# A change to a kernel

A Trainium2 kernel in raw Bass. Each change is traced through the code before it is run; then its result is given, and at the end why.

## The inputs

From the reference program:

~~~python
kernel_name = 'mk_rec_standalone_d1_rec_r8_5995a4'
~~~

The reference program's inputs, by name, type and shape:

~~~text
r_x: int32 [512, 39]
L0_rec_emb: float32 [39000, 16]
L0_rec_sen_w1: float32 [39, 39]
L0_rec_sen_b1: float32 [39]
L0_rec_sen_w2: float32 [39, 39]
L0_rec_sen_b2: float32 [39]
L0_rec_Wb1: float32 [16, 16]
L0_rec_Wb2: float32 [16, 16]
L0_rec_mw0: float32 [400, 23712]
L0_rec_mb0: float32 [400]
L0_rec_g0: float32 [400]
L0_rec_be0: float32 [400]
L0_rec_mw1: float32 [400, 400]
L0_rec_mb1: float32 [400]
L0_rec_g1: float32 [400]
L0_rec_be1: float32 [400]
L0_rec_mw2: float32 [400, 400]
L0_rec_mb2: float32 [400]
L0_rec_g2: float32 [400]
L0_rec_be2: float32 [400]
L0_rec_mw3: float32 [1, 400]
L0_rec_mb3: float32 [1]
~~~

## The kernel

This version passes the check below.

~~~python
import numpy as np
import concourse.bass as bass
from concourse import mybir
from contextlib import ExitStack
BATCH, FIELDS, CHANNELS, ROWS_PER_FIELD = 512, 39, 16, 1000
HIDDEN = 400
EPS = 1e-5
P = 128
BT = BATCH // P
SLOTS = P // CHANNELS
BLOCKS = -(-FIELDS // SLOTS)
LAST = BLOCKS - 1
WIDTH = [min(SLOTS, FIELDS - SLOTS * j) for j in range(BLOCKS)]
ROWS = [CHANNELS * w for w in WIDTH]
PAIRS = FIELDS * (FIELDS - 1) // 2
OC = 4
CH = HIDDEN // OC
PICKED = 10
GATHERED = [len([f for f in range(SLOTS * j, SLOTS * j + WIDTH[j]) if f >= PICKED]) for j in range(BLOCKS)]
X_CHUNKS = [(0, 4), (4, 8), (8, 10)]
TR, TT = 125, 8
PARTS = 3
TMAX = 4
PER_STEP = {1: 4, 2: 2, 3: 1, 4: 1}
def branch_steps():
    steps = [("diag", 0, 0), ("rot", 1, 0), ("rot", 1, 1), ("diag", 1, 0)]
    steps += [("rot", 2, k) for k in range(4)] + [("diag", 2, 0)]
    steps += [("rot", 3, k) for k in range(8)] + [("diag", 3, 0)]
    steps += [("rot", 4, k) for k in range(7)] + [("diag", 4, 0)]
    return steps
def step_tiles(kind, J, k):
    w = WIDTH[J]
    if kind == "rot":
        per = PER_STEP[J]
        return [[(SLOTS * I + a, SLOTS * J + (a + r) % w) for a in range(SLOTS)]
                for r in range(per * k, per * k + per) for I in range(J)]
    tiles = [[tuple(sorted((SLOTS * J + a, SLOTS * J + (a + r) % w))) for a in range(w)] for r in (1, 2, 3)]
    if J in (1, 3):
        tiles.append([(SLOTS * b + a, SLOTS * b + a + 4) for b in (J - 1, J) for a in range(4)])
    return tiles
STEPS = branch_steps()
NSTEP = len(STEPS)
TILES = [len(step_tiles(*s)) for s in STEPS]
STEP_ROWS = [ROWS[J] if kind == "diag" else P for kind, J, _ in STEPS]
NB = 2
def section(kind, J):
    return STEPS.index((kind, J, 0))
BESIDE_PE, BESIDE_ACT, BESIDE_DVE = {}, {}, {}
def beside(plan, after, *work):
    plan.setdefault(after, []).append(work)
def place_block(br, J, turn, lag=1):
    beside(BESIDE_PE, turn, "turn", br, J)
    beside(BESIDE_ACT, turn + lag, "turn", br, J)
    beside(BESIDE_PE, turn + lag, "project", br, J)
    beside(BESIDE_ACT, turn + 2 * lag, "project", br, J)
GATE_AFTER = 16
for pair in range(PICKED // 2):
    if pair == SLOTS // 2:
        beside(BESIDE_PE, -1, "turn", 0, 0)
    beside(BESIDE_PE, -1, "pick", pair)
beside(BESIDE_PE, -1, "project", 0, 0)
beside(BESIDE_ACT, -1, "turn", 0, 0)
beside(BESIDE_ACT, -1, "project", 0, 0)
place_block(0, 1, -1, 0)
place_block(0, 2, 1)
place_block(0, 3, 5)
place_block(0, 4, 11)
beside(BESIDE_DVE, GATE_AFTER - 1, "gate", 0)
for stage in range(4):
    beside(BESIDE_PE, GATE_AFTER + stage, "gate", stage)
    if stage < 3:
        beside(BESIDE_ACT, GATE_AFTER + stage + 1, "gate", stage)
for J in range(BLOCKS):
    beside(BESIDE_DVE, GATE_AFTER + 4 + J, "gate", 3, J)
    place_block(1, J, GATE_AFTER + 5 + J)
def walk(work_beside):
    out, n = [(*w,) for w in work_beside.get(-1, [])], 0
    while n < NB * NSTEP:
        count = 1
        while (n + count) % NSTEP and STEPS[(n + count) % NSTEP][:2] == STEPS[n % NSTEP][:2] \
                and n + count - 1 not in work_beside:
            count += 1
        if count > 2 and count % 2:
            count -= 1
        out.append(("run", n, count))
        n += count
        if n - 1 in work_beside:
            out += work_beside[n - 1]
    return out
def over_run(engine, first, count, body):
    if count <= 2:
        for i in range(count):
            body(i, (first + i) % 2)
        return
    with engine.Fori(0, count, 2) as i:
        for h in range(2):
            body(i + h, (first + h) % 2)
def last_diag(n):
    return max([m for m in range(n) if STEPS[m % NSTEP][0] == "diag"], default=-2)
def operand_dmas(kind, J):
    return 1 if kind == "rot" else 7 + 4 * (J in (1, 3))
def operand_count(n):
    return sum(16 * operand_dmas(*STEPS[m % NSTEP][:2]) for m in range(n + 1) if m % 2 == n % 2)
def build(nc, x_in, xt_in, emb_in, sen_w_in, sen_b_in, wb_in, w0_in, w12_in, w3_in, b3_in, affine_in, y_out):
    fp32, fp32r, i32 = mybir.dt.float32, mybir.dt.float32r, mybir.dt.int32
    bf16, fp16 = mybir.dt.bfloat16, mybir.dt.float16
    ALU = mybir.AluOpType
    ACT = mybir.ActivationFunctionType
    AX = mybir.AxisListType
    scratch = nc.dram_tensor("blocks", (NB, BLOCKS, 3 * P, BATCH), fp32, kind="Internal").ap()
    w0_at, off = [], 0
    for br in range(NB):
        for m in range(NSTEP):
            w0_at.append(off)
            off += STEP_ROWS[m] * TILES[m] * HIDDEN
    ctx = ExitStack()
    with ctx:
        def sb(name, shape, dt=fp32):
            return ctx.enter_context(nc.sbuf_tensor(name, shape, dt))
        def sem(name):
            return ctx.enter_context(nc.semaphore(name))
        index = sb("index", [P, BT, FIELDS], i32)
        field_base = sb("field_base", [P, BT, FIELDS], i32)
        table_row = sb("table_row", [P, BT * FIELDS], i32)
        rows_b = sb("rows_b", [P, BT, FIELDS * CHANNELS])
        ident = sb("ident", [P, P])
        sen_w = sb("sen_w", [FIELDS, 2, FIELDS])
        sen_b = sb("sen_b", [FIELDS, 2])
        wb_diag = sb("wb_diag", [P, NB, P])
        w3 = sb("w3", [CH, OC])
        b3 = sb("b3", [1, 1])
        affine = sb("affine", [CH, 9, OC])
        zmax = sb("zmax", [P, BT * FIELDS])
        gate_t = sb("gate_t", [FIELDS, 3, BATCH])
        emb_t = sb("emb_t", [P, 2, BATCH])
        proj_t = sb("proj_t", [P, NB, BLOCKS, BATCH])
        opA = sb("opA", [P, TMAX, BATCH])
        opB = sb("opB", [P, 2, TMAX, BATCH])
        feat = sb("feat", [P, 2, TMAX, BATCH])
        feat_hi = sb("feat_hi", [P, 2, TMAX, BATCH], fp32r)
        feat_lo = sb("feat_lo", [P, 2, TMAX, BATCH], fp32r)
        w_raw = sb("w_raw", [P, 2, TMAX, HIDDEN])
        w_hi = sb("w_hi", [P, 2, TMAX, HIDDEN], fp32r)
        w_lo = sb("w_lo", [P, 2, TMAX, HIDDEN], fp32r)
        h0_b = opB[:, 0, :, 0:HIDDEN]
        x_all = [a.bitcast(i32) for a in (feat[:, 0, :, :], feat[:, 1, :, :], proj_t[:, 1, 0:2, :])]
        x_half = sb("x_half", [P, PICKED, BATCH], fp16)
        w_raw_flat = w_raw[0:TR, :, :, :].rearrange("p s t o -> p (s t o)")
        table = w_raw_flat[:, 0:PICKED * P]
        rest = w_raw_flat[:, PICKED * P:2 * PICKED * P]
        parts = sb("parts", [TR, PICKED, TT, PARTS, CHANNELS], bf16)
        row_of = sb("row_of", [TR, TT], i32)
        row_ofs = sb("row_ofs", [TR, TT])
        onehot = [sb("onehot", [TR, TT, 2, BATCH], bf16)[:, :, :, :],
                  opB[0:TR, :, :, :].rearrange("p s t b -> p (s t b)").bitcast(bf16).rearrange(
                      "p (t h b) -> p t h b", h=2, b=BATCH)]
        by_field = lambda a: a.rearrange("p (f t e) -> p f t e", f=PICKED, t=TT)
        stats = sb("stats", [CH, OC, 6])
        mean_var = sb("mean_var", [CH, OC, 2])
        norm = sb("norm", [CH, 5, OC])
        eps = sb("eps", [CH, 1])
        unused = sb("unused", [CH, 1])
        y_sb = sb("y_sb", [1, BATCH])
        bank = [ctx.enter_context(nc.psum_tensor(f"bank{i}", [P, 512], fp32)) for i in range(8)]
        acc = bank[0:BT]
        emb_ps, proj_ps, gate_ps0, gate_ps1 = [bank[4], bank[6]], bank[5], bank[6], bank[7]
        index_in = sem("index_in")
        index_made = sem("index_made")
        gathered = [sem(f"gathered{j}") for j in range(BLOCKS)]
        xt_in_sem = [sem(f"xt_in{q}") for q in range(len(X_CHUNKS))]
        table_in = sem("table_in")
        row_of_made = sem("row_of_made")
        row_ofs_ready = sem("row_ofs_ready")
        x_half_ready = sem("x_half_ready")
        part_ready = sem("part_ready")
        rest_ready = sem("rest_ready")
        parts_ready = sem("parts_ready")
        onehot_ready = sem("onehot_ready")
        onehot_used = sem("onehot_used")
        picked = sem("picked")
        const_in = sem("const_in")
        wb_zero = sem("wb_zero")
        ident_made = sem("ident_made")
        eps_made = sem("eps_made")
        acc_done = sem("acc_done")
        embt_ps_ready = sem("embt_ps_ready")
        embt_ready = sem("embt_ready")
        proj_ps_ready = sem("proj_ps_ready")
        proj_ready = sem("proj_ready")
        v_stored = [sem(f"v_stored{j}") for j in range(BLOCKS)]
        p_stored = [sem(f"p_stored{j}") for j in range(BLOCKS)]
        w_in = [sem(f"w_in{s}") for s in range(2)]
        op_in = [sem(f"op_in{s}") for s in range(2)]
        feat_ready = sem("feat_ready")
        feat_hi_ready = sem("feat_hi_ready")
        feat_lo_ready = sem("feat_lo_ready")
        w_hi_ready = sem("w_hi_ready")
        w_lo_ready = sem("w_lo_ready")
        step_done = sem("step_done")
        z_ready = sem("z_ready")
        gate_ps_ready = sem("gate_ps_ready")
        gate_ready = sem("gate_ready")
        gated = sem("gated")
        h0_copied = sem("h0_copied")
        h_ready = sem("h_ready")
        dve_chain = sem("dve_chain")
        var_ready = sem("var_ready")
        root_ready = sem("root_ready")
        norm_ready = sem("norm_ready")
        act_hi_ready = sem("act_hi_ready")
        act_lo_ready = sem("act_lo_ready")
        act_ready = sem("act_ready")
        last_lo_ready = sem("last_lo_ready")
        y_ps_ready = sem("y_ps_ready")
        y_ready = sem("y_ready")
        y_stored = sem("y_stored")
        block = ctx.enter_context(nc.Block())
        @block.sync
        def _(sp):
            sp.dma_start(index[:, :, :], x_in.rearrange("(t p) f -> p t f", p=P)).then_inc(index_in, 16)
            def indices(q):
                a, b = X_CHUNKS[q]
                sp.dma_start(x_all[q][:, 0:b - a, :], xt_in[a:b, :].partition_broadcast(P)).then_inc(xt_in_sem[q], 16)
            indices(0)
            sp.dma_start(table.rearrange("p (f x) -> p f x", f=PICKED),
                         emb_in[0:PICKED * ROWS_PER_FIELD, :].rearrange(
                             "(f p t) e -> p f (t e)", f=PICKED, t=TT)).then_inc(table_in, 16)
            indices(1)
            indices(2)
            sp.wait_ge(wb_zero, 1)
            for br in range(NB):
                for a in range(SLOTS):
                    c = CHANNELS * a
                    sp.dma_start(wb_diag[c:c + CHANNELS, br, c:c + CHANNELS], wb_in[br, :, :]).then_inc(const_in, 16)
            sp.dma_start(sen_w[:, :, :], sen_w_in.rearrange("l k o -> k l o")).then_inc(const_in, 16)
            sp.dma_start(sen_b[:, :], sen_b_in).then_inc(const_in, 16)
            sp.dma_start(w3[:, :], w3_in).then_inc(const_in, 16)
            sp.dma_start(b3[:, :], b3_in).then_inc(const_in, 16)
            sp.dma_start(affine[:, :, :], affine_in).then_inc(const_in, 16)
            def weights(n, first, s, i):
                m = first % NSTEP
                size = STEP_ROWS[m] * TILES[m] * HIDDEN
                src = w0_in[bass.ds(w0_at[first] + i * size, size)].rearrange(
                    "(p x) -> p x", p=STEP_ROWS[m])
                dst = w_raw[0:STEP_ROWS[m], s, 0:TILES[m], :].rearrange("p t o -> p (t o)")
                sp.dma_start(dst, src).then_inc(w_in[s], 16)
            def slices(br, J, row, rows, count, step):
                a = scratch[br, J, bass.ds(row, rows), :]
                return bass.AP(a.tensor, a.offset, [a.ap[0], [step * BATCH, count], a.ap[-1]],
                               runtime_checks=a.runtime_checks)
            def operands(br, kind, J, k, s):
                if kind == "rot":
                    per = PER_STEP[J]
                    sp.dma_start(opB[:, s, 0:per, :], slices(br, J, k * (per * CHANNELS), P, per, CHANNELS)).then_inc(op_in[s], 16)
                    return
                R = ROWS[J]
                sp.dma_start(opB[0:R, s, 0:3, :], slices(br, J, R + CHANNELS, R, 3, CHANNELS)).then_inc(op_in[s], 16)
                for t, r in enumerate((1, 2, 3)):
                    c = CHANNELS * r
                    sp.dma_start(opA[0:R - c, t, :], scratch[br, J, 2 * R:3 * R - c, :]).then_inc(op_in[s], 16)
                    sp.dma_start(opA[R - c:R, t, :], scratch[br, J, R - c:R, :]).then_inc(op_in[s], 16)
                if J in (1, 3):
                    H = P // 2
                    for u, b in enumerate((J - 1, J)):
                        sp.dma_start(opA[H * u:H * u + H, 3, :], scratch[br, b, 2 * P:2 * P + H, :]).then_inc(op_in[s], 16)
                        sp.dma_start(opB[H * u:H * u + H, s, 3, :], scratch[br, b, H:P, :]).then_inc(op_in[s], 16)
            sp.wait_ge(parts_ready, 1)
            for _, n0, count in walk({}):
                br, m0 = divmod(n0, NSTEP)
                kind, J, k0 = STEPS[m0]
                def body(i, s):
                    if n0 >= 2:
                        sp.wait_ge(w_lo_ready, n0 + i - 1)
                    elif not isinstance(i, int) or n0 + i >= 2:
                        sp.wait_ge(w_lo_ready, n0 + i - 1)
                    weights(n0 + i, n0, s, i)
                    if kind == "diag" and last_diag(n0) == n0 - 1:
                        sp.wait_ge(feat_ready, n0)
                    elif n0 >= 2 or (isinstance(i, int) and n0 + i >= 2):
                        sp.wait_ge(feat_ready, n0 + i - 1)
                    sp.wait_ge(v_stored[J], 16 * (br + 1))
                    if kind == "diag":
                        sp.wait_ge(p_stored[J], 16 * (br + 1))
                    operands(br, kind, J, k0 + i, s)
                over_run(sp, n0, count, body)
            for layer in range(2):
                n = NB * NSTEP + layer
                sp.wait_ge(w_lo_ready, n - 1)
                sp.dma_start(w_raw[0:CH, n % 2, :, :], w12_in[:, OC * layer:OC * (layer + 1), :]).then_inc(w_in[n % 2], 16)
            sp.wait_ge(y_ready, 1)
            sp.dma_start(y_out, y_sb[:, :]).then_inc(y_stored, 16)
            sp.wait_ge(y_stored, 16)
        @block.gpsimd
        def _(pool):
            pool.iota(field_base[:, :, :], pattern=[[0, BT], [ROWS_PER_FIELD, FIELDS]], base=0,
                      channel_multiplier=0).then_inc(index_made, 1)
            pool.iota(row_of[:, :], pattern=[[1, TT]], base=0, channel_multiplier=TT).then_inc(row_of_made, 1)
            pool.wait_ge(ident_made, 1)
            pool.affine_select(out=ident[:, :], in_=ident[:, :], compare_op=ALU.not_equal, fill=1.0, base=0,
                               pattern=[[-1, P]], channel_multiplier=1).then_inc(ident_made, 1)
            pool.wait_ge(index_in, 16)
            pool.wait_ge(index_made, 1)
            pool.tensor_tensor(table_row[:, :].rearrange("p (f t) -> p t f", t=BT), index[:, :, :],
                               field_base[:, :, :], ALU.add).then_inc(index_made, 1)
            pool.wait_ge(index_made, 2)
            for j in range(BLOCKS):
                for f in range(max(SLOTS * j, PICKED), SLOTS * j + WIDTH[j]):
                    for t in range(BT):
                        pool.indirect_dma_start(
                            rows_b[:, t, CHANNELS * f:CHANNELS * (f + 1)], None, emb_in,
                            bass.IndirectOffsetOnAxis(ap=table_row[:, BT * f + t:BT * f + t + 1], axis=0),
                        ).then_inc(gathered[j], 16)
            for layer in range(2):
                for c in range(OC - 1):
                    pool.wait_ge(act_ready, OC * layer + c + 1)
                    pool.tensor_tensor(feat_lo[0:CH, layer, c, :], feat[0:CH, layer, c, :],
                                       feat_hi[0:CH, layer, c, :].bitcast(fp32), ALU.subtract).then_inc(act_lo_ready, 1)
                if layer == 0:
                    n = NB * NSTEP + 1
                    pool.wait_ge(w_hi_ready, n + 1)
                    pool.tensor_tensor(w_lo[0:CH, n % 2, :, :], w_raw[0:CH, n % 2, :, :],
                                       w_hi[0:CH, n % 2, :, :].bitcast(fp32), ALU.subtract).then_inc(w_lo_ready, 1)
        @block.scalar
        def _(act):
            def turn(br, J):
                m, R = br * BLOCKS + J, ROWS[J]
                act.wait_ge(embt_ps_ready, m + 1)
                if m >= 2:
                    o = m - 2
                    act.wait_ge(v_stored[o % BLOCKS], 16 * (o // BLOCKS + 1))
                    act.wait_ge(proj_ps_ready, o + 1)
                act.activation(emb_t[0:R, m % 2, :], emb_ps[m % 2][0:R, :], ACT.Copy).then_inc(embt_ready, 1)
                act.wait_ge(embt_ready, m + 1)
                act.dma_start(scratch[br, J, 0:2 * R, :].rearrange("(u r) b -> r u b", u=2),
                              emb_t[0:R, m % 2:m % 2 + 1, :].to_broadcast([R, 2, BATCH])).then_inc(v_stored[J], 16)
            def project(br, J):
                m, R = br * BLOCKS + J, ROWS[J]
                act.wait_ge(proj_ps_ready, m + 1)
                act.activation(proj_t[0:R, br, J, :], proj_ps[0:R, :], ACT.Copy).then_inc(proj_ready, 1)
                act.wait_ge(proj_ready, m + 1)
                act.dma_start(scratch[br, J, 2 * R:3 * R, :], proj_t[0:R, br, J, :]).then_inc(p_stored[J], 16)
            def gate(stage):
                act.wait_ge(gate_ps_ready, stage + 1)
                if stage == 0:
                    act.activation(gate_t[:, 0, :], gate_ps0[0:FIELDS, :], ACT.Copy).then_inc(gate_ready, 1)
                elif stage == 1:
                    act.activation(gate_t[:, 1, :], gate_ps1[0:FIELDS, :], ACT.Relu, bias=sen_b[:, 0:1]).then_inc(gate_ready, 1)
                elif stage == 2:
                    act.activation(gate_t[:, 2, :], gate_ps0[0:FIELDS, :], ACT.Relu, bias=sen_b[:, 1:2]).then_inc(gate_ready, 1)
            act.wait_ge(row_of_made, 1)
            act.activation(row_ofs[:, :], row_of[:, :], ACT.Copy).then_inc(row_ofs_ready, 1)
            def indices(q):
                act.wait_ge(xt_in_sem[q], 16)
                a, b = X_CHUNKS[q]
                act.activation(x_half[:, a:b, :], x_all[q][:, 0:b - a, :], ACT.Copy).then_inc(x_half_ready, 1)
            indices(0)
            act.wait_ge(table_in, 16)
            act.activation(parts[:, :, :, 0, :], by_field(table), ACT.Copy).then_inc(part_ready, 1)
            act.wait_ge(rest_ready, 1)
            act.activation(parts[:, :, :, 1, :], by_field(rest), ACT.Copy).then_inc(part_ready, 1)
            indices(1)
            indices(2)
            act.wait_ge(const_in, 16 * (NB * SLOTS + 5))
            beside_steps = {"turn": turn, "project": project, "gate": gate}
            for what, *args in walk(BESIDE_ACT):
                if what != "run":
                    beside_steps[what](*args)
                else:
                    n0, count = args
                    T, R = TILES[n0 % NSTEP], STEP_ROWS[n0 % NSTEP]
                    def body(i, s):
                        act.wait_ge(w_in[s], w_arrived(n0, i, s))
                        if n0 >= 2 or (isinstance(i, int) and n0 + i >= 2):
                            act.wait_ge(step_done, n0 + i - 1)
                        act.activation(w_hi[0:R, s, 0:T, :], w_raw[0:R, s, 0:T, :], ACT.Copy).then_inc(w_hi_ready, 1)
                        act.wait_ge(feat_ready, n0 + i + 1)
                        act.activation(feat_hi[0:R, s, 0:T, :], feat[0:R, s, 0:T, :], ACT.Copy).then_inc(feat_hi_ready, 1)
                    over_run(act, n0, count, body)
            def hidden_weights(layer):
                n = NB * NSTEP + layer
                act.wait_ge(w_in[n % 2], 16 * (n // 2 + 1))
                act.activation(w_hi[0:CH, n % 2, :, :], w_raw[0:CH, n % 2, :, :], ACT.Copy).then_inc(w_hi_ready, 1)
            act.wait_ge(step_done, NB * NSTEP - 1)
            hidden_weights(0)
            act.wait_ge(eps_made, 1)
            act.activation(unused[:, :], eps[:, :], ACT.Sqrt)
            for t in range(BT):
                act.wait_ge(acc_done, t + 1)
                act.activation(h0_b[:, t, :], acc[t][:, 0:HIDDEN], ACT.Copy).then_inc(h0_copied, 1)
            for layer in range(3):
                src = bank[4:8] if layer % 2 == 0 else bank[0:4]
                def root(c):
                    act.wait_ge(var_ready, OC * layer + c + 1)
                    if layer >= 1:
                        act.wait_ge(norm_ready, OC * (layer - 1) + c + 1)
                    act.activation(norm[:, 0, c:c + 1], mean_var[:, c, 1:2], ACT.Sqrt, bias=eps[:, :]).then_inc(root_ready, 1)
                root(0)
                for c in range(OC):
                    act.wait_ge(norm_ready, OC * layer + c + 1)
                    if layer < 2:
                        act.activation(feat_hi[0:CH, layer, c, :], src[c][0:CH, :], ACT.Relu,
                                       bias=norm[:, 4, c:c + 1], scale=norm[:, 1, c:c + 1]).then_inc(act_hi_ready, 1)
                        if c + 1 < OC:
                            root(c + 1)
                    act.activation(feat[0:CH, layer % 2, c, :], src[c][0:CH, :], ACT.Relu,
                                   bias=norm[:, 4, c:c + 1], scale=norm[:, 1, c:c + 1]).then_inc(act_ready, 1)
                    if layer == 2 and c + 1 < OC:
                        root(c + 1)
                if layer == 0:
                    hidden_weights(1)
            act.wait_ge(y_ps_ready, 1)
            act.activation(y_sb[:, :], bank[0][0:1, :], ACT.Identity, bias=b3[:, 0:1]).then_inc(y_ready, 1)
        @block.vector
        def _(dve):
            dve.memset(wb_diag[:, :, :], 0.0).then_inc(wb_zero, 1)
            dve.memset(ident[:, :], 0.0).then_inc(ident_made, 1)
            dve.memset(eps[:, :], EPS).then_inc(eps_made, 1)
            def compare(pair):
                if pair >= 2:
                    dve.wait_ge(onehot_used, pair - 1)
                for t in range(TT):
                    last = dve.tensor_scalar(onehot[pair % 2][:, t, :, :], x_half[0:TR, 2 * pair:2 * pair + 2, :],
                                             row_ofs[:, t:t + 1], None, ALU.is_equal)
                last.then_inc(onehot_ready, 1)
            def collect(first, count, pairs):
                dve.wait_ge(onehot_used, pairs)
                for t in range(BT):
                    dve.tensor_reduce(
                        rows_b[:, t, CHANNELS * first:CHANNELS * (first + count)].rearrange("p (f e) -> p f e", e=CHANNELS),
                        acc[t][:, PARTS * CHANNELS * first:PARTS * CHANNELS * (first + count)].rearrange(
                            "p (f q e) -> p f e q", q=PARTS, e=CHANNELS),
                        AX.X, ALU.add).then_inc(picked, 1)
            dve.wait_ge(row_ofs_ready, 1)
            dve.wait_ge(x_half_ready, 1)
            compare(0)
            dve.wait_ge(part_ready, 1)
            dve.tensor_tensor(by_field(rest), by_field(table), parts[:, :, :, 0, :], ALU.subtract).then_inc(rest_ready, 1)
            dve.wait_ge(part_ready, 2)
            dve.tensor_tensor(parts[:, :, :, 2, :], by_field(rest), parts[:, :, :, 1, :], ALU.subtract).then_inc(parts_ready, 1)
            compare(1)
            dve.wait_ge(x_half_ready, 2)
            compare(2)
            compare(3)
            dve.wait_ge(x_half_ready, 3)
            compare(4)
            collect(0, SLOTS, SLOTS // 2)
            collect(SLOTS, PICKED - SLOTS, PICKED // 2)
            def gate(stage, j=None):
                if stage == 0:
                    for j in range(1, BLOCKS):
                        dve.wait_ge(gathered[j], 16 * BT * GATHERED[j])
                    dve.tensor_reduce(zmax[:, :], rows_b[:, :, :].rearrange("p t (f e) -> p (t f) e", e=CHANNELS),
                                      AX.X, ALU.max).then_inc(z_ready, 1)
                if stage == 3:
                    dve.wait_ge(gate_ps_ready, 4)
                    dve.wait_ge(embt_ps_ready, BLOCKS)
                    w = WIDTH[j]
                    rows = rows_b[:, :, P * j:P * j + ROWS[j]].rearrange("p t (f e) -> p t f e", e=CHANNELS)
                    a = gate_ps1[:, 0:BT * FIELDS].rearrange("p (t f) -> p t f", t=BT)
                    a = a[:, :, SLOTS * j:SLOTS * j + w].unsqueeze(3).to_broadcast([P, BT, w, CHANNELS])
                    dve.tensor_tensor(rows, rows, a, ALU.mult).then_inc(gated, 1)
            def product(br, kind, J, n, s, T, R):
                dst = feat[0:R, s, 0:T, :]
                if kind == "diag":
                    a, b = opA[0:R, 0:T, :], opB[0:R, s, 0:T, :]
                elif J == 1:
                    a = proj_t[:, br, 0:1, :].to_broadcast([P, T, BATCH])
                    b = opB[:, s, 0:T, :]
                elif J == 2:
                    dst = dst.rearrange("p (r i) b -> p r i b", i=2)
                    a = proj_t[:, br, 0:2, :].unsqueeze(1).to_broadcast([P, 2, 2, BATCH])
                    b = opB[:, s, 0:2, :].unsqueeze(2).to_broadcast([P, 2, 2, BATCH])
                else:
                    a = proj_t[:, br, 0:J, :]
                    b = opB[:, s, 0:1, :].to_broadcast([P, T, BATCH])
                dve.tensor_tensor(dst, a, b, ALU.mult).then_inc(feat_ready, 1)
            for what, *args in walk(BESIDE_DVE):
                if what != "run":
                    gate(*args)
                    continue
                n0, count = args
                br, m0 = divmod(n0, NSTEP)
                kind, J, _ = STEPS[m0]
                T, R = TILES[m0], STEP_ROWS[m0]
                if kind == "rot":
                    dve.wait_ge(proj_ready, br * BLOCKS + J)
                def body(i, s):
                    def low_weights():
                        dve.wait_ge(w_hi_ready, n0 + i + 1)
                        dve.tensor_tensor(w_lo[0:R, s, 0:T, :], w_raw[0:R, s, 0:T, :],
                                          w_hi[0:R, s, 0:T, :].bitcast(fp32), ALU.subtract).then_inc(w_lo_ready, 1)
                    if n0 == 0:
                        low_weights()
                    dve.wait_ge(op_in[s], op_arrived(n0, i, s))
                    product(br, kind, J, n0 + i, s, T, R)
                    if n0 > 0:
                        low_weights()
                    dve.wait_ge(feat_hi_ready, n0 + i + 1)
                    dve.tensor_tensor(feat_lo[0:R, s, 0:T, :], feat[0:R, s, 0:T, :],
                                      feat_hi[0:R, s, 0:T, :].bitcast(fp32), ALU.subtract).then_inc(feat_lo_ready, 1)
                over_run(dve, n0, count, body)
            chain = [0]
            def link(ins):
                chain[0] += 1
                ins.then_inc(dve_chain, 1)
                dve.wait_ge(dve_chain, chain[0])
            dve.wait_ge(const_in, 16 * (NB * SLOTS + 5))
            n = NB * NSTEP
            dve.wait_ge(w_hi_ready, n + 1)
            dve.tensor_tensor(w_lo[0:CH, n % 2, :, :], w_raw[0:CH, n % 2, :, :],
                              w_hi[0:CH, n % 2, :, :].bitcast(fp32), ALU.subtract).then_inc(w_lo_ready, 1)
            for layer in range(3):
                src = bank[4:8] if layer % 2 == 0 else bank[0:4]
                def statistics(c):
                    dve.wait_ge(h_ready, OC * layer + c + 1)
                    link(dve.bn_stats(stats[:, c, :], src[c][0:CH, :]))
                    if layer >= 1:
                        dve.wait_ge(root_ready, OC * (layer - 1) + c + 1)
                    dve.bn_aggr(mean_var[:, c, :], stats[:, c, :]).then_inc(var_ready, 1)
                def scale_and_shift(c):
                    col = lambda q: norm[:, q, c:c + 1]
                    bias, gain, beta = (affine[:, 3 * layer + q, c:c + 1] for q in range(3))
                    dve.wait_ge(var_ready, OC * layer + c + 1)
                    if layer >= 1:
                        dve.wait_ge(act_ready, OC * (layer - 1) + c + 1)
                    link(dve.tensor_tensor(col(2), mean_var[:, c, 0:1], bias, ALU.add))
                    dve.tensor_tensor(col(3), bias, col(2), ALU.subtract).then_inc(dve_chain, 1)
                    chain[0] += 1
                    dve.wait_ge(root_ready, OC * layer + c + 1)
                    link(dve.reciprocal(col(0), col(0)))
                    link(dve.tensor_tensor(col(1), gain, col(0), ALU.mult))
                    dve.scalar_tensor_tensor(out=col(4), in0=col(3), scalar=col(1), in1=beta, op0=ALU.mult,
                                             op1=ALU.add).then_inc(norm_ready, 1)
                for c in range(OC):
                    statistics(c)
                    scale_and_shift(c)
                if layer < 2:
                    dve.wait_ge(act_ready, OC * (layer + 1))
                    dve.tensor_tensor(feat_lo[0:CH, layer, OC - 1, :], feat[0:CH, layer, OC - 1, :],
                                      feat_hi[0:CH, layer, OC - 1, :].bitcast(fp32), ALU.subtract).then_inc(last_lo_ready, 1)
        @block.tensor
        def _(pe):
            def turn(br, J):
                m, R = br * BLOCKS + J, ROWS[J]
                if br == 0 and SLOTS * J < PICKED:
                    pe.wait_ge(picked, BT * (J + 1))
                if br == 0 and GATHERED[J]:
                    pe.wait_ge(gathered[J], 16 * BT * GATHERED[J])
                if br == 1:
                    pe.wait_ge(gated, J + 1)
                if m >= 2:
                    pe.wait_ge(embt_ready, m - 1)
                for t in range(BT):
                    last = pe.transpose(emb_ps[m % 2][0:R, t * P:(t + 1) * P],
                                        rows_b[:, t, P * J:P * J + R], ident[:, :])
                last.then_inc(embt_ps_ready, 1)
            def project(br, J):
                m, R = br * BLOCKS + J, ROWS[J]
                pe.wait_ge(embt_ready, m + 1)
                if m >= 1:
                    pe.wait_ge(proj_ready, m)
                if m == 0:
                    pe.wait_ge(const_in, 16 * (NB * SLOTS + 5))
                pe.matmul(proj_ps[0:R, :], wb_diag[0:R, br, 0:R], emb_t[0:R, m % 2, :],
                          start=True, stop=True).then_inc(proj_ps_ready, 1)
            def gate(stage):
                if stage == 0:
                    pe.wait_ge(z_ready, 1)
                    for t in range(BT):
                        last = pe.transpose(gate_ps0[0:FIELDS, t * P:(t + 1) * P],
                                            zmax[:, t * FIELDS:(t + 1) * FIELDS], ident[:, :])
                elif stage < 3:
                    pe.wait_ge(gate_ready, stage)
                    dst = (gate_ps0, gate_ps1)[stage % 2]
                    last = pe.matmul(dst[0:FIELDS, :], sen_w[:, stage - 1, :], gate_t[:, stage - 1, :],
                                     start=True, stop=True)
                else:
                    pe.wait_ge(gate_ready, 3)
                    for t in range(BT):
                        last = pe.transpose(gate_ps1[:, t * FIELDS:(t + 1) * FIELDS],
                                            gate_t[:, 2, t * P:(t + 1) * P], ident[0:FIELDS, 0:FIELDS])
                last.then_inc(gate_ps_ready, 1)
            def pick(pair):
                if pair == 0:
                    pe.wait_ge(parts_ready, 1)
                pe.wait_ge(onehot_ready, pair + 1)
                for h in range(2):
                    f = 2 * pair + h
                    for b in range(BT):
                        for t in range(TT):
                            last = pe.matmul(acc[b][:, f * PARTS * CHANNELS:(f + 1) * PARTS * CHANNELS],
                                             onehot[pair % 2][:, t, h, b * P:(b + 1) * P],
                                             parts[:, f, t, :, :].rearrange("p q e -> p (q e)"),
                                             start=(t == 0), stop=(t == TT - 1))
                last.then_inc(onehot_used, 1)
            pe.wait_ge(ident_made, 2)
            beside_steps = {"turn": turn, "project": project, "gate": gate, "pick": pick}
            for what, *args in walk(BESIDE_PE):
                if what != "run":
                    beside_steps[what](*args)
                else:
                    n0, count = args
                    T, R = TILES[n0 % NSTEP], STEP_ROWS[n0 % NSTEP]
                    if n0 == NB * NSTEP - 1:
                        break
                    def body(i, s):
                        pe.wait_ge(w_lo_ready, n0 + i + 1)
                        pe.wait_ge(feat_lo_ready, n0 + i + 1)
                        for q in range(T):
                            for t in range(BT):
                                hi = feat_hi[0:R, s, q, t * P:(t + 1) * P]
                                lo = feat_lo[0:R, s, q, t * P:(t + 1) * P]
                                out = acc[t][:, 0:HIDDEN]
                                first = n0 == 0 and q == 0
                                pe.matmul(out, hi, w_hi[0:R, s, q, :], start=first, stop=False)
                                pe.matmul(out, hi, w_lo[0:R, s, q, :], start=False, stop=False)
                                last = pe.matmul(out, lo, w_hi[0:R, s, q, :], start=False, stop=False)
                        last.then_inc(step_done, 1)
                    over_run(pe, n0, count, body)
            def turn_sums(t):
                pe.wait_ge(h0_copied, t + 1)
                for c in range(OC):
                    last = pe.transpose(bank[4 + c][0:CH, t * P:(t + 1) * P], h0_b[:, t, c * CH:(c + 1) * CH], ident[:, :])
                    if t == BT - 1:
                        last.then_inc(h_ready, 1)
            n = NB * NSTEP - 1
            T, R, s = TILES[n % NSTEP], STEP_ROWS[n % NSTEP], n % 2
            pe.wait_ge(w_lo_ready, n + 1)
            pe.wait_ge(feat_lo_ready, n + 1)
            for t in range(BT):
                for q in range(T):
                    hi = feat_hi[0:R, s, q, t * P:(t + 1) * P]
                    lo = feat_lo[0:R, s, q, t * P:(t + 1) * P]
                    out = acc[t][:, 0:HIDDEN]
                    pe.matmul(out, hi, w_hi[0:R, s, q, :], start=False, stop=False)
                    pe.matmul(out, hi, w_lo[0:R, s, q, :], start=False, stop=False)
                    last = pe.matmul(out, lo, w_hi[0:R, s, q, :], start=False, stop=q == T - 1)
                last.then_inc(acc_done, 1)
                if t >= 1:
                    turn_sums(t - 1)
            turn_sums(BT - 1)
            for layer in range(2):
                dst = bank[0:4] if layer % 2 == 0 else bank[4:8]
                def product(k, c, weights, inputs, start=False, stop=False):
                    return pe.matmul(dst[c][0:CH, :], weights[0:CH, layer, k, c * CH:(c + 1) * CH],
                                     inputs[0:CH, layer, k, :], start=start, stop=stop)
                pe.wait_ge(w_lo_ready, NB * NSTEP + layer + 1)
                for k in range(OC // 2):
                    pe.wait_ge(act_hi_ready, OC * layer + k + 1)
                    for c in range(OC):
                        product(k, c, w_hi, feat_hi, start=(k == 0))
                        product(k, c, w_lo, feat_hi)
                for k in range(OC // 2):
                    pe.wait_ge(act_lo_ready, (OC - 1) * layer + k + 1)
                    for c in range(OC):
                        product(k, c, w_hi, feat_lo)
                for c in range(OC):
                    for k in range(OC // 2, OC):
                        if c == 0:
                            pe.wait_ge(act_hi_ready, OC * layer + k + 1)
                        product(k, c, w_hi, feat_hi)
                        product(k, c, w_lo, feat_hi)
                    for k in range(OC // 2, OC):
                        if c == 0 and k < OC - 1:
                            pe.wait_ge(act_lo_ready, (OC - 1) * layer + k + 1)
                        elif c == 0:
                            pe.wait_ge(last_lo_ready, layer + 1)
                        last = product(k, c, w_hi, feat_lo, stop=(k == OC - 1))
                    last.then_inc(h_ready, 1)
            for k in range(OC):
                pe.wait_ge(act_ready, 2 * OC + k + 1)
                last = pe.matmul(bank[0][0:1, :], w3[:, k:k + 1], feat[0:CH, 0, k, :],
                                 start=(k == 0), stop=(k == OC - 1))
            last.then_inc(y_ps_ready, 1)
def w_arrived(n0, i, s):
    if isinstance(i, int):
        return 16 * ((n0 + i) // 2 + 1)
    h = (s - n0) % 2
    return 16 * ((n0 + h) // 2 + 1) + 8 * (i - h)
def op_arrived(n0, i, s):
    if isinstance(i, int):
        return operand_count(n0 + i)
    h = (s - n0) % 2
    kind, J, _ = STEPS[n0 % NSTEP]
    return operand_count(n0 + h) + 8 * operand_dmas(kind, J) * (i - h)
def pair_column(i, j):
    return i * (2 * FIELDS - i - 1) // 2 + (j - i - 1)
def weight_layout():
    out = []
    for br in range(NB):
        for s in STEPS:
            cols = np.array([[br * PAIRS + pair_column(i, j) for i, j in tile] for tile in step_tiles(*s)])
            cols = cols[:, :, None] * CHANNELS + np.arange(CHANNELS)
            out.append(cols.reshape(len(cols), -1).T)
    return out
def kernel(**inputs):
    import concourse.bacc as bacc
    from concourse.bass_utils import run_bass_kernel_spmd
    get = lambda name: np.asarray(inputs["L0_rec_" + name])
    w0t = get("mw0").T
    arrays = {
        "x": np.asarray(inputs["r_x"]),
        "xt": np.asarray(inputs["r_x"]).T[0:PICKED * SLOTS],
        "emb": get("emb"),
        "sen_w": np.stack([get("sen_w1").T, get("sen_w2").T]),
        "sen_b": np.stack([get("sen_b1"), get("sen_b2")], axis=1),
        "wb": np.stack([get("Wb1").T, get("Wb2").T]),
        "w0": np.concatenate([w0t[cols].reshape(-1) for cols in weight_layout()]),
        "w12": np.concatenate([get(n).T.reshape(OC, CH, HIDDEN).transpose(1, 0, 2) for n in ("mw1", "mw2")], axis=1),
        "w3": get("mw3").reshape(OC, CH).T,
        "b3": get("mb3").reshape(1, 1),
        "affine": np.stack([get(f"{n}{l}").reshape(OC, CH).T for l in range(3) for n in ("mb", "g", "be")], axis=1),
    }
    arrays = {f"in_{k}": np.ascontiguousarray(v) for k, v in arrays.items()}
    nc = bacc.Bacc("TRN2", target_bir_lowering=False, num_devices=1)
    args = [nc.dram_tensor(k, v.shape, mybir.dt.from_np(v.dtype), kind="ExternalInput").ap() for k, v in arrays.items()]
    y = nc.dram_tensor("out_y", (1, BATCH), mybir.dt.float32, kind="ExternalOutput").ap()
    build(nc, *args, y)
    r = run_bass_kernel_spmd(nc, [arrays], core_ids=[0])
    return r.results[0]["out_y"].reshape(BATCH, 1)
~~~

## The check

Each version is built for the chip and then run in the instruction-level simulator with its race detector on. The run must end, and the outputs must be finite and agree with the reference within bounds. A version can fail by a data race, a semaphore race, a deadlock, NaN or inf, wrong values, a read of memory that it has not written, or a refusal by the build. The simulator fills memory that was never written with NaN and refuses most reads of bytes that still belong to an earlier tile. The race detector takes semaphore waits and drains, with what follows from them, as order. Queue order serves between TensorE's matmuls and transposes, except in the row-tile case below; on another engine it does not order a compute instruction's write after an earlier compute instruction's read, whatever the distance. It also counts as data races, when nothing orders them, two engines on one PSUM bank and 32-partition quadrant, reads included; two matmuls from different row tiles of one tiling mode into one bank and quadrant; and two Pool instructions in which different Q7 cores both read or both write the same 16 partitions, the cores being counted from each operand's start partition. A wait on an engine's compute instruction covers its earlier compute instructions. Most reads of SBUF or PSUM bytes last written under another tensor's name are refused, padding included.

## Change 1, to the kernel above

~~~diff
--- before.py
+++ after.py
@@ -100,7 +100,7 @@
 def operand_dmas(kind, J):
     return 1 if kind == "rot" else 7 + 4 * (J in (1, 3))
 def operand_count(n):
-    return sum(16 * operand_dmas(*STEPS[m % NSTEP][:2]) for m in range(n + 1) if m % 2 == n % 2)
+    return sum(16 * (3 if m == 0 else operand_dmas(*STEPS[m % NSTEP][:2])) for m in range(n + 1) if m % 2 == n % 2)
 def build(nc, x_in, xt_in, emb_in, sen_w_in, sen_b_in, wb_in, w0_in, w12_in, w3_in, b3_in, affine_in, y_out):
     fp32, fp32r, i32 = mybir.dt.float32, mybir.dt.float32r, mybir.dt.int32
     bf16, fp16 = mybir.dt.bfloat16, mybir.dt.float16
@@ -191,6 +191,10 @@
         p_stored = [sem(f"p_stored{j}") for j in range(BLOCKS)]
         w_in = [sem(f"w_in{s}") for s in range(2)]
         op_in = [sem(f"op_in{s}") for s in range(2)]
+        first_in = [sem(f"first_in{t}") for t in range(TILES[0] - 1)]
+        first_feat_ready = sem("first_feat_ready")
+        first_hi_ready = sem("first_hi_ready")
+        first_lo_ready = sem("first_lo_ready")
         feat_ready = sem("feat_ready")
         feat_hi_ready = sem("feat_hi_ready")
         feat_lo_ready = sem("feat_lo_ready")
@@ -248,6 +252,10 @@
                 a = scratch[br, J, bass.ds(row, rows), :]
                 return bass.AP(a.tensor, a.offset, [a.ap[0], [step * BATCH, count], a.ap[-1]],
                                runtime_checks=a.runtime_checks)
+            def first_operands(br, J, t, r, signal):
+                R, c = ROWS[J], CHANNELS * r
+                sp.dma_start(opA[0:R - c, t, :], scratch[br, J, 2 * R:3 * R - c, :]).then_inc(signal, 16)
+                sp.dma_start(opA[R - c:R, t, :], scratch[br, J, R - c:R, :]).then_inc(signal, 16)
             def operands(br, kind, J, k, s):
                 if kind == "rot":
                     per = PER_STEP[J]
@@ -256,24 +264,31 @@
                 R = ROWS[J]
                 sp.dma_start(opB[0:R, s, 0:3, :], slices(br, J, R + CHANNELS, R, 3, CHANNELS)).then_inc(op_in[s], 16)
                 for t, r in enumerate((1, 2, 3)):
-                    c = CHANNELS * r
-                    sp.dma_start(opA[0:R - c, t, :], scratch[br, J, 2 * R:3 * R - c, :]).then_inc(op_in[s], 16)
-                    sp.dma_start(opA[R - c:R, t, :], scratch[br, J, R - c:R, :]).then_inc(op_in[s], 16)
+                    first_operands(br, J, t, r, op_in[s])
                 if J in (1, 3):
                     H = P // 2
                     for u, b in enumerate((J - 1, J)):
                         sp.dma_start(opA[H * u:H * u + H, 3, :], scratch[br, b, 2 * P:2 * P + H, :]).then_inc(op_in[s], 16)
                         sp.dma_start(opB[H * u:H * u + H, s, 3, :], scratch[br, b, H:P, :]).then_inc(op_in[s], 16)
             sp.wait_ge(parts_ready, 1)
+            weights(0, 0, 0, 0)
+            weights(1, 1, 1, 0)
+            sp.wait_ge(v_stored[0], 16)
+            for t in range(TILES[0]):
+                signal = first_in[t] if t < TILES[0] - 1 else op_in[0]
+                sp.dma_start(opB[:, 0, t, :], scratch[0, 0, P + CHANNELS * (t + 1):2 * P + CHANNELS * (t + 1), :]).then_inc(signal, 16)
+                if t == 0:
+                    sp.wait_ge(p_stored[0], 16)
+                first_operands(0, 0, t, t + 1, signal)
             for _, n0, count in walk({}):
+                if n0 == 0:
+                    continue
                 br, m0 = divmod(n0, NSTEP)
                 kind, J, k0 = STEPS[m0]
                 def body(i, s):
-                    if n0 >= 2:
+                    if not (isinstance(i, int) and n0 + i == 1):
                         sp.wait_ge(w_lo_ready, n0 + i - 1)
-                    elif not isinstance(i, int) or n0 + i >= 2:
-                        sp.wait_ge(w_lo_ready, n0 + i - 1)
-                    weights(n0 + i, n0, s, i)
+                        weights(n0 + i, n0, s, i)
                     if kind == "diag" and last_diag(n0) == n0 - 1:
                         sp.wait_ge(feat_ready, n0)
                     elif n0 >= 2 or (isinstance(i, int) and n0 + i >= 2):
@@ -362,6 +377,14 @@
             indices(2)
             act.wait_ge(const_in, 16 * (NB * SLOTS + 5))
             beside_steps = {"turn": turn, "project": project, "gate": gate}
+            def first_step():
+                act.wait_ge(w_in[0], 16)
+                act.activation(w_hi[:, 0, 0:TILES[0], :], w_raw[:, 0, 0:TILES[0], :], ACT.Copy).then_inc(w_hi_ready, 1)
+                for t in range(TILES[0]):
+                    last = t == TILES[0] - 1
+                    act.wait_ge(*((feat_ready, 1) if last else (first_feat_ready, t + 1)))
+                    act.activation(feat_hi[:, 0, t, :], feat[:, 0, t, :], ACT.Copy).then_inc(
+                        feat_hi_ready if last else first_hi_ready, 1)
             for what, *args in walk(BESIDE_ACT):
                 if what != "run":
                     beside_steps[what](*args)
@@ -369,6 +392,9 @@
                     n0, count = args
                     T, R = TILES[n0 % NSTEP], STEP_ROWS[n0 % NSTEP]
                     def body(i, s):
+                        if n0 == 0:
+                            first_step()
+                            return
                         act.wait_ge(w_in[s], w_arrived(n0, i, s))
                         if n0 >= 2 or (isinstance(i, int) and n0 + i >= 2):
                             act.wait_ge(step_done, n0 + i - 1)
@@ -474,6 +500,21 @@
                     a = proj_t[:, br, 0:J, :]
                     b = opB[:, s, 0:1, :].to_broadcast([P, T, BATCH])
                 dve.tensor_tensor(dst, a, b, ALU.mult).then_inc(feat_ready, 1)
+            def first_step():
+                dve.wait_ge(w_hi_ready, 1)
+                dve.tensor_tensor(w_lo[:, 0, 0:TILES[0], :], w_raw[:, 0, 0:TILES[0], :],
+                                  w_hi[:, 0, 0:TILES[0], :].bitcast(fp32), ALU.subtract).then_inc(w_lo_ready, 1)
+                for t in range(TILES[0] + 1):
+                    last = t == TILES[0] - 1
+                    if t < TILES[0]:
+                        dve.wait_ge(*((op_in[0], operand_count(0)) if last else (first_in[t], 16 * 3)))
+                        dve.tensor_tensor(feat[:, 0, t, :], opA[:, t, :], opB[:, 0, t, :], ALU.mult).then_inc(
+                            feat_ready if last else first_feat_ready, 1)
+                    if t >= 1:
+                        u, last = t - 1, t == TILES[0]
+                        dve.wait_ge(*((feat_hi_ready, 1) if last else (first_hi_ready, u + 1)))
+                        dve.tensor_tensor(feat_lo[:, 0, u, :], feat[:, 0, u, :], feat_hi[:, 0, u, :].bitcast(fp32),
+                                          ALU.subtract).then_inc(feat_lo_ready if last else first_lo_ready, 1)
             for what, *args in walk(BESIDE_DVE):
                 if what != "run":
                     gate(*args)
@@ -490,11 +531,11 @@
                         dve.tensor_tensor(w_lo[0:R, s, 0:T, :], w_raw[0:R, s, 0:T, :],
                                           w_hi[0:R, s, 0:T, :].bitcast(fp32), ALU.subtract).then_inc(w_lo_ready, 1)
                     if n0 == 0:
-                        low_weights()
+                        first_step()
+                        return
                     dve.wait_ge(op_in[s], op_arrived(n0, i, s))
                     product(br, kind, J, n0 + i, s, T, R)
-                    if n0 > 0:
-                        low_weights()
+                    low_weights()
                     dve.wait_ge(feat_hi_ready, n0 + i + 1)
                     dve.tensor_tensor(feat_lo[0:R, s, 0:T, :], feat[0:R, s, 0:T, :],
                                       feat_hi[0:R, s, 0:T, :].bitcast(fp32), ALU.subtract).then_inc(feat_lo_ready, 1)
@@ -605,8 +646,11 @@
                         break
                     def body(i, s):
                         pe.wait_ge(w_lo_ready, n0 + i + 1)
-                        pe.wait_ge(feat_lo_ready, n0 + i + 1)
+                        if n0 > 0:
+                            pe.wait_ge(feat_lo_ready, n0 + i + 1)
                         for q in range(T):
+                            if n0 == 0:
+                                pe.wait_ge(*((feat_lo_ready, 1) if q == T - 1 else (first_lo_ready, q + 1)))
                             for t in range(BT):
                                 hi = feat_hi[0:R, s, q, t * P:(t + 1) * P]
                                 lo = feat_lo[0:R, s, q, t * P:(t + 1) * P]
~~~

### Trace

1. Diff inventory, in order.
- `operand_count`: step 0 now counts 3 DMAs instead of 7, for the `op_in` targets.
- Five new semaphores: `first_in[0..1]`, `first_feat_ready`, `first_hi_ready`, `first_lo_ready`.
- SP: `first_operands` holds the two `opA` DMAs of one rotation. `operands` calls it for diagonal steps.
- SP: step 0 is unrolled. `weights(0..)` and `weights(1..)` are issued, then `opB[:, 0, t, :]` and `opA[:, t, :]` per tile. The walk skips `n0 == 0`, and step 1 skips its weights.
- ACT: `first_step` copies `w_hi` slot 0 once and `feat_hi[:, 0, t, :]` per tile.
- DVE: `first_step` makes `w_lo`, then per tile `feat` and `feat_lo`. Later steps always call `low_weights` after the product.
- PE: for `n0 == 0` the `feat_lo` wait becomes a wait per `q`.

2. Shapes. `STEPS[0]` is `("diag", 0, 0)`, so w = 8, ROWS[0] = 128, and `J in (1, 3)` is false. TILES[0] = 3, hence `first_in` has 2 entries. NSTEP = 1+2+1+4+1+8+1+7+1 = 26. The first runs of `walk({})` are (0, 1), (1, 2), (3, 1). Step 26, the branch 1 diagonal, has n0 = 26 and takes the general path.

3. Are the `op_in[0]` totals right? Tile 2 signals `op_in[0]` with one `opB` DMA and two `opA` DMAs: 48. `operand_count(0)` = 16*3 = 48. Tiles 0 and 1 each put 3*16 = 48 on their own `first_in[t]`, and DVE waits for `16 * 3`. Step 2 adds one rot DMA: `operand_count(2)` = 48+16 = 64, which matches. Step 26 still counts 7, and `operands` issues 1+6 = 7. The counts hold, and each in-flight tile has its own semaphore.

4. Weights. `weights(0, 0, 0, 0)` and `weights(1, 1, 1, 0)` follow `sp.wait_ge(parts_ready, 1)`. The `w_raw` bytes held `table` and `rest`. DVE's last read of `rest` raises `parts_ready` after `part_ready` 2, which covers both ACT reads. TILES[1] = 4 tiles fit slot 1. In the walk, n = 1 skips weights, and n = 2 waits `w_lo_ready` 1 before refilling slot 0. No weights are sent twice: `w_in[1]` gets 16 for step 1.

5. May `opB` be overwritten after `v_stored[0]` alone? `onehot[1]` aliases `opB`, last read by pick 3. The plan places `turn(0, 0)` before pick 4 and after pick 3. The PE transposes raise `embt_ps_ready`, ACT waits on it, and then stores with `v_stored[0]`. Picks 1 and 3 are therefore finished, and the DVE comparisons that fed them too. The overwrite is ordered.

6. What does each `opB` DMA read from `scratch`, and who wrote it? `turn` writes `scratch[br, J, 0:2 * R, :]`, rows 0 to 255, and signals `v_stored[0]`. `project` writes `scratch[br, J, 2 * R:3 * R, :]`, rows 256 to 383, and signals `p_stored[0]`.
The new source is `scratch[0, 0, P + CHANNELS * (t + 1):2 * P + CHANNELS * (t + 1), :]`.
- t = 0: rows 144 to 271.
- t = 1: rows 160 to 287.
- t = 2: rows 176 to 303.
These match the old `slices(br, J, R + CHANNELS, R, 3, CHANNELS)`, whose rows are 144+p+16t. The addresses are right, but every one runs past row 255 into the projected rows: 256 to 271 for t = 0.

7. Which wait precedes the t = 0 read? SP has `sp.wait_ge(v_stored[0], 16)`, then the `opB` DMA, and only then `if t == 0: sp.wait_ge(p_stored[0], 16)`. The old path waited `p_stored[J]` for `kind == "diag"` before any operand DMA. The read of rows 256 to 271 now has only `v_stored[0]` before it.

8. Could something else order it? The projection store is issued by ACT after `proj_ready`, later than the store that signals `v_stored[0]`. Nothing SP waits on earlier (`wb_zero`, `parts_ready`, `v_stored[0]`) follows the projection store. `parts_ready` comes from DVE well before the turn. The two DMAs sit on different queues, SP's and ACT's. The Trainium skill's page on DMA says only the completion semaphore orders a DMA that reads what another wrote. The later `p_stored[0]` wait holds back following instructions, not a DMA already issued. So the read of scratch rows 256 to 271 and the projection's write of them are unordered. The values land in `opB[112:128, 0, 0, :]`, used in the wrap-around products of rotation 1. Read early, they would be never-written DRAM.

9. Tiles 1 and 2 are issued after the `p_stored[0]` wait, so rows up to 303 are covered. `opA` for t = 0 reads rows 256 to 367 and 112 to 127, also after the wait.

10. DVE and ACT exchange for step 0. DVE: product 0, product 1, low 0, product 2, low 1, low 2. ACT: waits `first_feat_ready` 1, 2, then `feat_ready` 1, and raises `first_hi_ready` 1, 2, then `feat_hi_ready` 1. DVE waits `first_hi_ready` 1 for u = 0, 2 for u = 1, then `feat_hi_ready` 1. No cycle appears. `feat[:, 0]` held index rows read by ACT under `x_half_ready` 1, which DVE waited on. All operands are SBUF fp32 or fp32r, with both inputs starting at partition 0.

11. PE step 0: q = 0 and 1 wait `first_lo_ready` 1 and 2, and q = 2 waits `feat_lo_ready` 1. The first `start=True` matmuls into banks 0 to 3 follow DVE's `collect`, since `w_lo_ready` is a later DVE instruction. SP's step 3 rewrites `opA` after `feat_ready` 2, past all three tile products.

12. Weighing. Counts, aliases and engine exchanges hold. One fault stands: the t = 0 `opB` DMA reads projected rows before the wait on `p_stored[0]`. Missing order exists on every schedule, so the race detector should report it. NaN from unwritten scratch is the timing-dependent second symptom. The forecast is a data race in DRAM on `scratch`, between SP's first `opB` load and ACT's first projection store.

Verdict before the run: it fails with a data race (chance of passing: 4 in 100).

### Result

The version produced NaN or inf.

~~~text
NonfiniteError: blocks has 8192 nan elements, 12.5%
~~~

## Trying a fix

Steps 6 to 8 found this fault. The message's `blocks` is `scratch`; 8192 elements are 16 rows, 256 to 271, of 512, and 12.5% of the 128-row `opB` load for t = 0. `p_stored[0]` must be awaited before that load.

~~~diff
--- before.py
+++ after.py
@@ -275,9 +275,8 @@
             weights(1, 1, 1, 0)
             sp.wait_ge(v_stored[0], 16)
+            sp.wait_ge(p_stored[0], 16)
             for t in range(TILES[0]):
                 signal = first_in[t] if t < TILES[0] - 1 else op_in[0]
                 sp.dma_start(opB[:, 0, t, :], scratch[0, 0, P + CHANNELS * (t + 1):2 * P + CHANNELS * (t + 1), :]).then_inc(signal, 16)
-                if t == 0:
-                    sp.wait_ge(p_stored[0], 16)
                 first_operands(0, 0, t, t + 1, signal)
             for _, n0, count in walk({}):
~~~

Both stores of block 0 are complete before SP issues any tile's operand load, so rows 144 to 303 are all written and ordered. No DMA is added, so the counts of 48 stay. The projection needs `const_in`, `picked` and other work before step 0, none of which waits on these loads, so no deadlock appears. Weights still leave early and the tiles keep their own signals. A second, hidden race in the tile exchange is the remaining, small risk. Chance of passing: 94 in 100.

The patched version passed the check.

The run confirms that the patched version passes as a whole; it was not run on a chip, and no run tested the change's other hunks alone. The patch cures the fault. It gives up the overlap of the t = 0 `opB` load with the projection. Splitting that load would keep most of it: rows 144 to 255 before the `p_stored[0]` wait and rows 256 to 271 after it, with `first_in[0]` then awaited at 64.

## Why change 1 failed

The deciding rule comes from the Trainium skill's page on DMA: only the completion semaphore orders a DMA that reads what another wrote. Before the change, the `p_stored[J]` wait stood ahead of every operand DMA of a diagonal step. On a chip (not run) nothing orders the moved pair either, so `opB[112:128, 0, 0, :]` could take stale bytes and the products would be wrong.

The trace in hindsight. The place was right: steps 6 to 8 give the rows, the missing wait and the unwritten DRAM. Step 12 went wrong in the ranking: "Missing order exists on every schedule, so the race detector should report it. NaN from unwritten scratch is the timing-dependent second symptom." It assumed, without checking, that the race report comes before the NaN report.

The printed order pointed the other way. On PE, `turn(0, 0)` is followed by the last pick, 2 * 4 * 8 = 64 matmuls, and only then by `project(0, 0)`; an ACT copy and a DMA follow that. SP issues the load straight after `v_stored[0]`. The projection's store therefore very likely came after the read, and the printed check says that never-written memory is NaN. Step 8 listed part of this chain but drew no timing from it. The patched version passed with the `op_in` totals of step 3 unchanged.

To carry over. When a load is split and a wait moves between the pieces, compute the rows each piece reads against the rows each semaphore covers. If the missing producer runs well after the read and the bytes, fp32 in DRAM as here, have no earlier writer, expect NaN before a race report.
